# A change to a kernel

A Trainium2 kernel in raw Bass. Each change is traced through the code before it is run; then its result is given, and at the end why.

## The inputs

From the reference program:

~~~python
kernel_name = 'mk_flamingo_gated_d1_seqx_r4_48e99e'
~~~

The reference program's inputs, by name, type and shape:

~~~text
x: float32 [4, 1024, 256]
ctx_1024: float32 [4, 77, 256]
_lenS2: int32 [4]
g_xattn: float32 [1]
g_ffn: float32 [1]
L0_xattn_W: float32 [256, 256]
L0_xattn_b: float32 [256]
L0_ffn_router_w: float32 [8, 256]
L0_ffn_w_gate: float32 [8, 512, 256]
L0_ffn_w_up: float32 [8, 512, 256]
L0_ffn_w_down: float32 [8, 256, 512]
~~~

## The kernel

This version passes the check below. Parts that the changes do not touch are left out, as marked.

~~~python
import concourse.bass as bass
from concourse import mybir
from contextlib import ExitStack
F32 = mybir.dt.float32
F32R = mybir.dt.float32r
BF16 = mybir.dt.bfloat16
I32 = mybir.dt.int32
U32 = mybir.dt.uint32
ALU = mybir.AluOpType
ACT = mybir.ActivationFunctionType
AX = mybir.AxisListType
P = 128
BATCH, SEQ, D = 4, 1024, 256
CTX = 77
NE, HID, TOPK = 8, 512, 2
N = BATCH * SEQ
DC, HC = D // P, HID // P
G = 4
GROUPS = N // (G * P)
HALF = GROUPS // 2
NT = N // P
QT = SEQ // P
KR = 96
OW = D + NE
EPS = 1e-5
MASKED = -float(2 ** 100)
REGION = N + P
TILES = (TOPK * N - NE) // P + NE
SPARE = TILES - TOPK * N // P
ROW = D + 1 + NE
TOK, CW = D, D + 1
XR = 8
TURNS = (TILES - 2) // XR
DOWN = 2 * HID
HALVES, HW = DC, DOWN + HC // DC * D
CUTS = 4
PIECE = HALVES * HW // CUTS
EARLY = 6
def moe_flamingo(nc, x, xT, ctx_rows, ctxT, lens, g_x, g_f, w_rows, wT, b_row, b_col, router, weights, out):
    sorted_rows = nc.dram_tensor("sorted_rows", (NE * REGION + SPARE * P, ROW), F32, kind="Internal").ap()
    es = ExitStack()
    with es:
        def sb(name, shape, dt=F32, stack=es):
            return stack.enter_context(nc.sbuf_tensor(name, shape, dt))
        def pb(name, shape, stack):
            return stack.enter_context(nc.psum_tensor(name, shape, F32))
        def sem(name):
            return es.enter_context(nc.semaphore(name))
# ... lines 49 to 55 left out
        lo = ExitStack()
        raw = [sb(f"raw{h}", [P, NE, HW], F32, lo) for h in range(HALVES)]
        lo.close()
        w_low = [sb(f"w_low{h}", [P, NE * HW], F32R) for h in range(HALVES)]
        w_high0 = sb("w_high0", [P, NE * HW], F32R)
        a = ExitStack()
        xg = sb("xg", [P, 2, G, D], F32, a)
        x2 = sb("x2", [P, 2, G, D], F32, a)
        xTg = sb("xTg", [P, 2, DC, G * P], F32, a)
        pay = sb("pay", [P, 2, G, ROW], F32, a)
        kr = sb("kr", [KR, BATCH, D], F32, a)
        krT = sb("krT", [P, BATCH, DC, KR], F32, a)
        ctxT_sb = sb("ctxT_sb", [P, DC, BATCH * CTX], F32, a)
        w_sb = sb("w_sb", [P, DC, D], F32, a)
# ... lines 70 to 88 left out
        st1 = sb("st1", [P, G, 6], F32, a)
        mv1 = sb("mv1", [P, G, 2], F32, a)
        sm = sb("sm", [P, 2, G, CTX], F32, a)
        mx = sb("mx", [P, G], F32, a)
        ve = sb("ve", [P, 2, 2 * G], F32, a)
# ... lines 94 to 98 left out
        rt = sb("rt", [P, 2, 2 * G], F32, a)
        nb = sb("nb", [P, 2, G], F32, a)
        sr = sb("sr", [P, 2, G, NE], F32, a)
        ex = sb("ex", [P, 2, G, CTX], F32, a)
        rs = sb("rs", [P, 2, G], F32, a)
        eT = sb("eT", [CTX, G * P], F32, a)
        rg = sb("rg", [P, G], F32, a)
        rgt = sb("rgt", [P, G], F32, a)
# ... lines 107 to 109 left out
        st2 = sb("st2", [P, G, 6], F32, a)
# ... lines 111 to 132 left out
        J = sb("J", [1, TILES], F32, a)
# ... lines 134 to 142 left out
        before = sb("before", [1, TILES], F32, a)
        rel = sb("rel", [1, TILES], F32, a)
        rel128 = sb("rel128", [1, TILES], F32, a)
        S = pb("S", [P, 2, 512], a)
        ET = pb("ET", [P, 512], a)
        R = pb("R", [P, 512], a)
        O = pb("O", [P, G, 512], a)
# ... lines 150 to 156 left out
        XT = pb("XT", [P, 2, 512], es)
        GT = pb("GT", [P, 512], es)
        UP = pb("UP", [P, 512], es)
        HT = pb("HT", [P, 512], es)
        Y = pb("Y", [P, 2, 512], es)
# ... lines 162 to 177 left out
        var_ready = sem("var_ready")
        ln_ready = sem("ln_ready")
        rsqrt_ready = sem("rsqrt_ready")
# ... lines 181 to 185 left out
        expT_copied = sem("expT_copied")
        attn_ready = sem("attn_ready")
        attn_used = sem("attn_used")
        bias2_ready = sem("bias2_ready")
        rows_normed = sem("rows_normed")
# ... lines 191 to 214 left out
        passed_sp = sem("passed_sp")
        passed_pool = sem("passed_pool")
        passed_dve = sem("passed_dve")
        x_loaded = [sem(f"x_loaded{i}") for i in range(2)]
        xT_loaded = [sem(f"xT_loaded{i}") for i in range(2)]
        x2_stored = [sem(f"x2_stored{i}") for i in range(2)]
        scattered = [sem(f"scattered{i}") for i in range(2)]
        tile_loaded = [sem(f"tile_loaded{i}") for i in range(XR)]
        SCATTERED0 = 16 * TOPK * G
        X2_STORED0 = 16
        Y_READY0 = 2
        Y_ADDED0 = 16 * 2
        SMALL = 16 * (BATCH + 9)
        STEPS = 26
        def turns(eng, turn):
            with eng.Fori(0, HALF - 1) as i:
                turn(2 * i, 0, i, 2)
                turn(2 * i + 1, 1, i, 2)
            turn(GROUPS - 2, 0, HALF - 1, 1)
            turn(GROUPS - 1, 1, HALF - 1, 0)
        block = es.enter_context(nc.Block())
        @block.sync
        def _(sp):
            x_v = x.rearrange("(n p) d -> p n d", p=P)
            out_v = out[0:N, :].rearrange("(n p) d -> p n d", p=P)
            xT_v = xT.rearrange("(c p) n -> p c n", p=P)
            def load_x(g, r):
                sp.dma_start(xg[:, r], x_v[:, bass.ds(g * G, G), :]).then_inc(x_loaded[r], 16)
            def load_xT(g, r):
                sp.dma_start(xTg[:, r], xT_v[:, :, bass.ds(g * (G * P), G * P)]).then_inc(xT_loaded[r], 16)
            def load_weights(e, done):
                for h in range(HALVES):
                    sp.dma_start(raw[h][:, bass.ds(e, 1), :].rearrange("p e n -> p (e n)"),
                                 weights[bass.ds(e, 1), :, h].rearrange("e p n -> p (e n)")).then_inc(done, 16)
            def small(dst, src):
                sp.dma_start(dst, src).then_inc(small_loaded, 16)
            sp.sem_inc(x2_stored[0], X2_STORED0)
            sp.sem_inc(x2_stored[1], X2_STORED0)
            sp.wait_ge(kr_zeroed, 1)
            small(kr[0:CTX, :, :], ctx_rows.rearrange("b k d -> k b d"))
            for b in range(BATCH):
                small(kr[CTX:CTX + NE, b, :], router)
            small(graw[:, 0:1], g_x.to_broadcast([P, 1]))
            small(graw[:, 1:2], g_f.to_broadcast([P, 1]))
            small(lens_i[:], lens.to_broadcast([P, BATCH]))
            small(w_sb[:], w_rows.rearrange("(c p) d -> p c d", p=P))
            small(bcol[:], b_col)
            small(ctxT_sb[:], ctxT.rearrange("(c p) k -> p c k", p=P))
            small(wT_sb[:, :, 0:D], wT.rearrange("(c p) d -> p c d", p=P))
            small(brow[0:1, 0:D], b_row)
            for g in range(2):
                load_x(g, g)
                load_xT(g, g)
            def turn(k, r, i, behind):
                if behind > 1:
                    sp.wait_ge(scores_ready, k + 1)
                    load_xT(k + 2, r)
                sp.wait_ge(attn_used, k + 1)
                sp.dma_start(out_v[:, bass.ds(k * G, G), :], x2[:, r]).then_inc(x2_stored[r], 16)
                if behind > 1:
                    load_x(k + 2, r)
                    load_weights(k, raw_loaded)
            turns(sp, turn)
            for e in range(EARLY, NE):
                load_weights(e, raw_late)
            sp.wait_ge(tables_ready, 1)
            for e in range(NE):
                at = sp.value_load(pad_row[0:1, e:e + 1], min_val=0, max_val=NE * REGION - P)
                sp.dma_start(sorted_rows[bass.ds(at, P), :], pad_tile[:]).then_inc(pads_written, 16)
            sp.wait_ge(pads_written, 16 * NE)
            for r in range(2):
                sp.wait_ge(scattered[r], SCATTERED0 + 16 * TOPK * G * HALF)
                sp.wait_ge(x2_stored[r], 16 * HALF + X2_STORED0)
            sp.wait_ge(y_added, Y_ADDED0)
            def load_tile(j, s):
                at = sp.value_load(tile_row[0:1, bass.ds(j, 1)], min_val=0,
                                   max_val=NE * REGION + (SPARE - 1) * P)
                sp.dma_start(xt[:, s], sorted_rows[bass.ds(at, P), :]).then_inc(tile_loaded[s], 16)
            for s in range(XR):
                load_tile(s, s)
            with sp.Fori(1, TILES // XR) as i:
                for s in range(XR):
                    sp.wait_ge(y_added, 16 * (XR * i + s - XR + 1) + Y_ADDED0)
                    load_tile(XR * i + s, s)
            for j in range(TILES // XR * XR, TILES):
                sp.wait_ge(y_added, 16 * (j - XR + 1) + Y_ADDED0)
                load_tile(j, j % XR)
            sp.wait_ge(y_added, 16 * TILES + Y_ADDED0)
        @block.gpsimd
        def _(pool):
            nc.gpsimd.memset(ident[:], 1.0)
            nc.gpsimd.memset(tri[:], 1.0)
            nc.gpsimd.memset(ones[:], 1.0)
            nc.gpsimd.memset(pad_tile[:], 0.0)
            nc.gpsimd.memset(one8[:], 1.0).then_inc(pool_consts, 1)
            pool.wait_ge(pool_consts, 1)
            nc.gpsimd.affine_select(out=ident[:], in_=ident[:], pattern=[[-1, P]], compare_op=ALU.is_equal,
                                    fill=0.0, base=0, channel_multiplier=1)
            nc.gpsimd.affine_select(out=tri[:], in_=tri[:], pattern=[[1, P]], compare_op=ALU.is_gt,
                                    fill=0.0, base=0, channel_multiplier=-1)
            for ramp, step, count, by_partition in ((kpos, 1, CTX, 0), (qpos, P, QT, 1), (iota_e, 1, NE, 0),
                                                    (region, REGION, NE, 0), (J, 1, TILES, 0), (tok, P, NT, 1),
                                                    (need, CUTS, NE, 0)):
                nc.gpsimd.iota(ramp[:], [[step, count]], base=2 if ramp is need else 0,
                               channel_multiplier=by_partition,
                               allow_small_or_imprecise_dtypes=True).then_inc(pool_consts, 1)
            nc.gpsimd.iota(pad_tile[:, TOK:TOK + 1].bitcast(I32), [[1, 1]], base=N,
                           channel_multiplier=1).then_inc(pads_ready, 1)
            pool.wait_ge(pads_ready, 1)
            spare = sorted_rows[NE * REGION:, :].rearrange("(k p) c -> p k c", p=P)
            for r, tiles in enumerate(((0, SPARE // 2), (SPARE // 2, SPARE))):
                count = tiles[1] - tiles[0]
                nc.gpsimd.dma_start(spare[:, tiles[0]:tiles[1], :],
                                    pad_tile[:].unsqueeze(1).to_broadcast([P, count, ROW])
                                    ).then_inc(scattered[r], SCATTERED0)
            nc.gpsimd.dma_start(out[N:N + P, :], pad_tile[:, 0:D]).then_inc(y_added, Y_ADDED0)
            def turn(k, r, i, behind):
                pool.wait_ge(rows_normed, k + 1)
                pool.wait_ge(slots_ready, k + 1)
                pool.sem_inc(passed_pool)
                for t in range(G):
                    for e in range(TOPK):
                        nc.gpsimd.indirect_dma_start(
                            out=sorted_rows,
                            out_offset=bass.IndirectOffsetOnAxis(ap=slot[:, r, e, t:t + 1], axis=0),
                            in_=pay[:, r, t, :], in_offset=None).then_inc(scattered[r], 16)
            turns(pool, turn)
            def add(j, s):
                pool.wait_ge(y_ready, j + 1 + Y_READY0)
                pool.wait_ge(y_added, 16 * j + Y_ADDED0)
                pool.sem_inc(passed_pool)
                nc.gpsimd.indirect_dma_start(
                    out=out, out_offset=bass.IndirectOffsetOnAxis(ap=xt[:, s, TOK:TOK + 1].bitcast(I32), axis=0),
                    in_=y[:, s % 2, :], in_offset=None, compute_op=ALU.add).then_inc(y_added, 16)
            with pool.Fori(0, TILES // XR) as i:
                for s in range(XR):
                    add(XR * i + s, s)
            for j in range(TILES // XR * XR, TILES):
                add(j, j % XR)
        @block.scalar
        def _(act):
            act.sem_inc(y_ready, Y_READY0)
            act.wait_ge(small_loaded, SMALL)
            nc.scalar.activation(gates[:], graw[:], ACT.Tanh).then_inc(gates_ready, 1)
            nc.scalar.preload_act_table_set("natural_log_exp_and_others")
            for b in range(BATCH):
                act.wait_ge(krT_ready, b + 1)
                nc.scalar.copy(krT[:, b], O[:, b, 0:DC * KR].rearrange("p (c k) -> p c k", c=DC)).then_inc(krT_copied, 1)
            act.wait_ge(wr_ready, 1)
            nc.scalar.copy(brow[0:1, D:OW], R[0:1, 0:NE])
            nc.scalar.copy(wT_sb[:, :, D:OW], ET[:, 0:DC * NE].rearrange("p (c k) -> p c k", c=DC)).then_inc(wr_copied, 1)
            for b in range(BATCH):
                act.wait_ge(vw_ready, b + 1)
                nc.scalar.copy(vw[:, b], O[0:CTX, b, 0:OW]).then_inc(vw_copied, 1)
            def inverse_sqrt(k, r):
                act.wait_ge(var_ready, k + 2)
                nc.scalar.activation(lnv[:], ve[:, r], ACT.Ln).then_inc(ln_ready, 1)
                act.wait_ge(ln_ready, k + 2)
                nc.scalar.activation(rt0[:], lnv[:], ACT.Exp, scale=-0.5).then_inc(rsqrt_ready, 1)
            def exponentials(g, q):
                act.wait_ge(negmax_ready, g + 1)
                for t in range(G):
                    last = nc.scalar.activation(ex[:, q, t], sm[:, q, t], ACT.Exp, bias=nb[:, q, t:t + 1],
                                                scale=rt[:, 1 - q, t:t + 1], accum_out=rs[:, q, t:t + 1])
                last.then_inc(exp_ready, 1)
            def copy_expT(g):
                act.wait_ge(expT_ready, g + 1)
                nc.scalar.copy(eT[:], ET[0:CTX, :]).then_inc(expT_copied, 1)
            inverse_sqrt(-1, 1)
            exponentials(0, 0)
            copy_expT(0)
            def turn(k, r, i, behind):
                def norm(t):
                    return nc.scalar.activation(pay[:, r, t, 0:D], x2[:, r, t], ACT.Identity,
                                                bias=nmr2[:, r, t:t + 1], scale=rstd2[:, r, t:t + 1])
                inverse_sqrt(k, r)
                if behind > 0:
                    exponentials(k + 1, 1 - r)
                act.wait_ge(gap_ready, k + 1)
                nc.scalar.activation(ed[:], dl[:], ACT.Exp).then_inc(gap_exp_ready, 1)
                act.wait_ge(bias2_ready, k + 1)
                act.wait_ge(scattered[r], 16 * TOPK * G * i + SCATTERED0)
                norm(0)
                norm(1)
                if behind > 0:
                    copy_expT(k + 1)
                norm(2)
                norm(3)
                nc.scalar.copy(pay[:, r, :, TOK].bitcast(I32), tok[:, bass.ds(k * G, G)]).then_inc(rows_normed, 1)
            turns(act, turn)
            def cut_high(e, h, at, size):
                return nc.scalar.copy(w_high[h][:, bass.ds(e * HW + at, size)],
                                      raw[h][:, bass.ds(e, 1), at:at + size].rearrange("p e n -> p (e n)"))
            def cut_all_high(e):
                for h in range(HALVES):
                    last = cut_high(e, h, 0, HW)
                last.then_inc(weight_high, 1)
            act.wait_ge(raw_loaded, 16 * HALVES * EARLY)
            cut_all_high(0)
            def tile_highs(j, s):
                act.wait_ge(tileT_ready, j + 1)
                nc.scalar.copy(xtT[:, s % 2, 0], XT[:, s % 2, 0:D]).then_inc(tile_high, 1)
            def silu(j, s):
                act.wait_ge(gate_ready, j + 1)
                nc.scalar.activation(hid[:], GT[:], ACT.Silu).then_inc(silu_ready, 1)
            def hidden_highs(j):
                act.wait_ge(hiddenT_ready, j + 1)
                nc.scalar.copy(hT[:, 0], HT[:]).then_inc(hidden_high, 1)
            def weigh(j, s, e):
                act.wait_ge(down_ready, j + 1)
                act.wait_ge(y_added, 16 * (j - 1) + Y_ADDED0)
                nc.scalar.mul(y[:, s % 2], Y[:, s % 2, 0:D], xt[:, s, bass.ds(e + CW, 1)]).then_inc(y_ready, 1)
            act.wait_ge(tables_ready, 1)
            is_skewed = act.value_load(skewed[:], min_val=0, max_val=1)
            with act.If(is_skewed == 1):
                act.wait_ge(raw_late, 16 * HALVES * (NE - EARLY))
                for e in range(1, NE):
                    cut_all_high(e)
# ... lines 433 to 435 left out
            def turn(j, s, after=2, piece_of=None):
                hidden_highs(j)
                e = act.value_load(tile_expert[0:1, bass.ds(j, 1)], min_val=0, max_val=NE - 1)
                if after > 0:
                    silu(j + 1, s + 1)
                if after > 1:
                    tile_highs(j + 2, s + 2)
                if piece_of is not None:
                    with act.If(is_skewed == 0):
                        at = s % CUTS * PIECE
                        cut_high(piece_of, at // HW, at % HW, PIECE).then_inc(weight_high, 1)
                weigh(j, s, e)
            act.wait_ge(raw_late, 16 * HALVES * (NE - EARLY))
            with act.Fori(0, NE // 2 - 1) as i:
                for s in range(XR):
# ... lines 451 to 459 left out
        def _(dve):
            tt, ts, stt = nc.vector.tensor_tensor, nc.vector.tensor_scalar, nc.vector.scalar_tensor_tensor
            def per_expert(v):
                return v.unsqueeze(2).to_broadcast([P, G, NE])
            def per_tile(v):
                return v.unsqueeze(1).to_broadcast([P, G, NE])
            nc.vector.memset(kr[:], 0.0).then_inc(kr_zeroed, 1)
            nc.vector.memset(carry[:], 0.0)
            nc.vector.memset(ve[:], 1.0)
            nc.vector.memset(ones_row[:], 1.0).then_inc(setup_steps, 1)
            dve.wait_ge(setup_steps, 1)
            dve.wait_ge(small_loaded, SMALL)
# ... lines 472 to 479 left out
            for b in range(BATCH):
                ts(kr[:, b], kr[:, b], kmv[:, b, 0:1], None, ALU.subtract).then_inc(keys_centred, 1)
            nc.vector.tensor_copy(lens_f[:], lens_i[:]).then_inc(setup_steps, 1)
            dve.wait_ge(setup_steps, 4)
            dve.wait_ge(pool_consts, 8)
# ... lines 485 to 489 left out
            dve.wait_ge(gates_ready, 1)
            base = [0, 0]
            def mark(ins):
                base[1] += 1
                ins.then_inc(dve_steps, 1)
                return base[1]
            def after(step):
                dve.wait_ge(dve_steps, base[0] + step)
            def statistics(st, source):
                for t in range(G):
                    last = nc.vector.bn_stats(st[:, t], source[:, t])
                return last
            def aggregates(mv, st):
                dve.sem_inc(passed_dve)
                for t in range(G):
                    last = nc.vector.bn_aggr(mv[:, t], st[:, t])
                return last
            def variances(out_, mv):
                return ts(out_, mv[:, :, 1], EPS, float(D), ALU.add, ALU.mult)
            def masked_scores(g, q, b):
                dve.wait_ge(scores_ready, g + 1)
                for t in range(G):
                    last = stt(out=sm[:, q, t], in0=kmask[:, bass.ds(b * CTX, CTX)],
                               scalar=qmask[:, bass.ds(g * G + t, 1)],
                               in1=S[:, q, t * KR:t * KR + CTX], op0=ALU.mult, op1=ALU.add)
                return last
            def router_part(q):
                nc.vector.tensor_copy(
                    sr[:, q], S[:, q, 0:G * KR].rearrange("p (t k) -> p t k", t=G)[:, :, CTX:CTX + NE]
                ).then_inc(scores_free, 1)
            def refine(k, r):
                dve.wait_ge(rsqrt_ready, k + 2)
                after(mark(tt(out=rt0sq[:], in0=rt0[:], in1=rt0[:], op=ALU.mult)))
                after(mark(tt(out=rt0v[:], in0=rt0sq[:], in1=ve[:, r], op=ALU.mult)))
                after(mark(ts(rt0c[:], rt0v[:], -0.5, 1.5, ALU.mult, ALU.add)))
                return mark(tt(out=rt[:, r], in0=rt0c[:], in1=rt0[:], op=ALU.mult))
            def negated_maxima(q):
                stt(out=nb[:, q], in0=mx[:], scalar=-1.0, in1=rt[:, 1 - q, 0:G],
                    op0=ALU.mult, op1=ALU.mult).then_inc(negmax_ready, 1)
            dve.wait_ge(x_loaded[0], 16)
            after(mark(statistics(st1, xg[:, 0])))
            after(mark(aggregates(mv1, st1)))
            variances(ve[:, 1, 0:G], mv1).then_inc(var_ready, 1)
            scores0 = mark(masked_scores(0, 0, 0))
            router_part(0)
            after(scores0)
            nc.vector.tensor_reduce(mx[:], sm[:, 0], axis=AX.X, op=ALU.max)
            after(refine(-1, 1))
            negated_maxima(0)
            base[0] = base[1]
            first = base[0]
            def turn(k, r, i, behind):
                base[0], base[1] = k * STEPS + first, 0
                q, b1 = 1 - r, i + r
                dve.wait_ge(exp_ready, k + 1)
                inv = mark(nc.vector.reciprocal(rg[:], rs[:, r]))
                if behind > 0:
                    dve.wait_ge(x_loaded[q], 16 * (i + r) + 16)
                    stats1 = mark(statistics(st1, xg[:, q]))
                after(inv)
                factor = mark(ts(rgt[:], rg[:], gates[:, 0:1], None, ALU.mult))
                if behind > 0:
                    after(stats1)
                    moments1 = mark(aggregates(mv1, st1))
                after(factor)
                dve.wait_ge(x2_stored[r], 16 * i + X2_STORED0)
                dve.wait_ge(attn_ready, k + 1)
                tt(out=lg0[:], in0=O[:, :, D:OW], in1=per_expert(rgt[:]), op=ALU.mult)
                for t in range(G):
                    last = stt(out=x2[:, r, t], in0=O[:, t, 0:D], scalar=rgt[:, t:t + 1], in1=xg[:, r, t],
                               op0=ALU.mult, op1=ALU.add)
                last.then_inc(attn_used, 1)
                if behind > 0:
                    after(moments1)
                    variances(ve[:, r, 0:G], mv1)
                dve.wait_ge(attn_used, k + 1)
                stats2 = mark(statistics(st2, x2[:, r]))
                sums = mark(tt(out=lg1[:], in0=lg0[:], in1=sr[:, r], op=ALU.add))
                after(stats2)
                moments2 = mark(aggregates(mv2, st2))
                after(moments2)
                variances(ve[:, r, G:2 * G], mv2).then_inc(var_ready, 1)
                if behind > 0:
                    scores = mark(masked_scores(k + 1, q, b1))
                    router_part(q)
                    after(scores)
                    nc.vector.tensor_reduce(mx[:], sm[:, q], axis=AX.X, op=ALU.max)
                after(refine(k, r))
                if behind > 0:
                    negated_maxima(q)
                root = mark(ts(rstd2[:, r], rt[:, r, G:2 * G], float(D) ** 0.5, None, ALU.mult))
                after(root)
                logits = mark(tt(out=lg[:], in0=lg1[:], in1=per_expert(rstd2[:, r]), op=ALU.mult))
                stt(out=nmr2[:, r], in0=mv2[:, :, 0], scalar=-1.0, in1=rstd2[:, r],
                    op0=ALU.mult, op1=ALU.mult).then_inc(bias2_ready, 1)
                after(logits)
                dve.sem_inc(passed_dve)
                for t in range(G):
                    last = nc.vector.max(m8[:, t], lg[:, t])
                largest = mark(last)
                after(largest)
                tt(out=dl[:], in0=m8[:, :, 1], in1=m8[:, :, 0], op=ALU.subtract).then_inc(gap_ready, 1)
                for t in range(G):
                    last = nc.vector.max_index(mi[:, t], m8[:, t], lg[:, t])
                after(mark(last))
                for e in range(TOPK):
                    last = tt(out=oh[:, e], in0=per_tile(iota_e[:]), in1=per_expert(mi[:, :, e]), op=ALU.is_equal)
# ... lines 597 to 613 left out
                with nc.allow_low_precision(reason="whole numbers below 2**24, summed in float32"):
                    nc.vector.tensor_reduce(slot[:, r], po[:], axis=AX.X, op=ALU.add)
                after(first_w)
                second_w = mark(tt(out=wk[:, 1], in0=wk[:, 0], in1=ed[:], op=ALU.mult))
                dve.wait_ge(picks_ready, k + 1)
                counted = mark(nc.vector.tensor_reduce(npicks[:], picks[:].rearrange("p t e -> p e t"),
                                                       axis=AX.X, op=ALU.add))
                after(second_w)
                for e in range(TOPK):
                    last = tt(out=cw[:, e], in0=oh[:, e], in1=per_expert(wk[:, e]), op=ALU.mult)
                weighed = mark(last)
                after(counted)
                carried = mark(tt(out=carry[:], in0=carry[:], in1=npicks[:], op=ALU.add))
                after(weighed)
                tt(out=pay[:, r, :, CW:ROW], in0=cw[:, 0], in1=cw[:, 1], op=ALU.add).then_inc(slots_ready, 1)
                if behind > 0:
                    assert base[1] == STEPS, base[1]
            turns(dve, turn)
            done = [0]
            def step(ins):
                done[0] += 1
                ins.then_inc(table_steps, 1)
                dve.wait_ge(table_steps, done[0])
            dve.wait_ge(counts_ready, 1)
            nc.vector.tensor_copy(cnt[:], R[0:1, 0:NE])
            step(ts(nti[:], R[0:1, 0:NE], float(P - 1), None, ALU.add))
            tt(out=pad_row[:], in0=region[0:1, :], in1=cnt[:], op=ALU.add)
            step(nc.vector.tensor_single_scalar(nts[:], nti[:], P.bit_length() - 1, ALU.logical_shift_right))
            step(nc.vector.tensor_copy(ntf[:], nts[:]))
            step(nc.vector.tensor_tensor_scan(cum[:], one8[:], ntf[:], 0.0, ALU.mult, ALU.add))
            tt(out=start[:], in0=cum[:], in1=ntf[:], op=ALU.subtract)
            step(tt(out=past[:], in0=J[:].unsqueeze(2).to_broadcast([1, TILES, NE]),
# ... lines 646 to 657 left out
            def cut_low(e, h, at, size):
                return tt(out=w_low[h][:, bass.ds(e * HW + at, size)],
                          in0=raw[h][:, bass.ds(e, 1), at:at + size].rearrange("p e n -> p (e n)"),
                          in1=w_high[h][:, bass.ds(e * HW + at, size)].bitcast(F32), op=ALU.subtract)
            def cut_all_low(e):
                dve.wait_ge(weight_high, e + 1)
                for h in range(HALVES):
                    last = cut_low(e, h, 0, HW)
                last.then_inc(weight_low, 1)
            cut_all_low(0)
            def tile_lows(j, s):
                dve.wait_ge(tile_high, j + 1)
                tt(out=xtT[:, s % 2, 1], in0=XT[:, s % 2, 0:D], in1=xtT[:, s % 2, 0].bitcast(F32),
                   op=ALU.subtract).then_inc(tile_low, 1)
            def gate_up(j, s):
                dve.wait_ge(up_ready, j + 1)
                tt(out=hid[:], in0=hid[:], in1=UP[:], op=ALU.mult).then_inc(hidden_ready, 1)
            def hidden_lows(j):
                dve.wait_ge(hidden_high, j + 1)
                tt(out=hT[:, 1], in0=HT[:], in1=hT[:, 0].bitcast(F32), op=ALU.subtract).then_inc(hidden_low, 1)
# ... lines 678 to 685 left out
            def turn(j, s, after=2, piece_of=None):
                hidden_lows(j)
                if after > 1:
                    tile_lows(j + 2, s + 2)
                if after == 1:
                    dve.wait_ge(silu_ready, j + 2)
                if after > 0:
                    gate_up(j + 1, s + 1)
                if piece_of is not None:
                    with dve.If(is_skewed == 0):
                        dve.wait_ge(weight_high, j + 2)
                        at = s % CUTS * PIECE
                        last = cut_low(piece_of, at // HW, at % HW, PIECE)
                        if s % CUTS == CUTS - 1:
                            last.then_inc(weight_low, 1)
# ... lines 701 to 711 left out
        def _(pe):
            mm = nc.tensor.matmul
            pe.wait_ge(pool_consts, 2)
            for b in range(BATCH):
                pe.wait_ge(keys_centred, b + 1)
                for c in range(DC):
                    last = nc.tensor.transpose(O[:, b, c * KR:(c + 1) * KR], kr[:, b, c * P:(c + 1) * P],
                                               ident[0:KR, 0:KR])
                last.then_inc(krT_ready, 1)
            pe.wait_ge(krT_copied, BATCH)
            def scores(g, r, b):
                for t in range(G):
                    for c in range(DC):
                        last = mm(S[:, r, t * KR:(t + 1) * KR], xTg[:, r, c, t * P:(t + 1) * P],
                                  krT[:, bass.ds(b, 1), c, :].rearrange("p b k -> p (b k)"),
                                  start=(c == 0), stop=(c == DC - 1))
                last.then_inc(scores_ready, 1)
            pe.wait_ge(small_loaded, SMALL)
            routerT = krT[:, 0, :, CTX:CTX + NE]
            for dc in range(DC):
# ... lines 732 to 737 left out
            for g in range(2):
                pe.wait_ge(xT_loaded[g], 16)
                scores(g, g, 0)
            pe.wait_ge(wr_copied, 1)
            for b in range(BATCH):
                for c in range(DC):
                    mm(O[0:CTX, b, 0:OW], ctxT_sb[:, c, b * CTX:(b + 1) * CTX], wT_sb[:, c], start=(c == 0), stop=False)
                mm(O[0:CTX, b, 0:OW], ones_row[:], brow[:], start=False, stop=True).then_inc(vw_ready, 1)
            pe.wait_ge(vw_copied, BATCH)
            def transpose_exp(g, r):
                pe.wait_ge(exp_ready, g + 1)
                for t in range(G):
                    last = nc.tensor.transpose(ET[0:CTX, t * P:(t + 1) * P], ex[:, r, t], ident[:])
                last.then_inc(expT_ready, 1)
            def attention(g, b):
                pe.wait_ge(expT_copied, g + 1)
                for t in range(G):
                    last = mm(O[:, t, 0:OW], eT[:, t * P:(t + 1) * P],
                              vw[:, bass.ds(b, 1), :].rearrange("p b k -> p (b k)"), start=True, stop=True)
                last.then_inc(attn_ready, 1)
            transpose_exp(0, 0)
            attention(0, 0)
            def turn(k, r, i, behind):
                if behind > 0:
                    pe.wait_ge(expT_copied, k + 1)
                    transpose_exp(k + 1, 1 - r)
                if behind > 1:
                    pe.wait_ge(xT_loaded[r], 16 * i + 32)
                    pe.wait_ge(scores_free, k + 1)
                    scores(k + 2, r, i + 1)
                pe.wait_ge(picks_ready, k + 1)
                ranks = R[:, 0:G * NE].rearrange("p (t e) -> p t e", t=G)
                mm(ranks, ones[:], carry[:].unsqueeze(1).to_broadcast([P, G, NE]), start=True, stop=False)
                for t in range(G - 1):
                    mm(ranks[:, t + 1:G], ones[:], picks[:, t:t + 1].to_broadcast([P, G - 1 - t, NE]),
                       start=False, stop=False, skip_group_check=True)
                mm(ranks, tri[:], picks[:], start=False, stop=True).then_inc(ranks_ready, 1)
                if behind > 0:
                    pe.wait_ge(attn_used, k + 1)
                    attention(k + 1, i + r)
            turns(pe, turn)
            pe.wait_ge(slots_ready, GROUPS)
            mm(R[:, 0:NE], ones[:], carry[:], start=True, stop=True).then_inc(counts_ready, 1)
            def expert(j):
                return pe.value_load(tile_expert[0:1, bass.ds(j, 1)], min_val=0, max_val=NE - 1)
            def transpose_tile(s):
                for c in range(DC):
                    last = nc.tensor.transpose(XT[:, s % 2, c * P:(c + 1) * P], xt[:, s % XR, c * P:(c + 1) * P], ident[:])
                last.then_inc(tileT_ready, 1)
            parts = (w_high, w_low)
            HI_LO = ((0, 0), (0, 1), (1, 0))
            def first_layer(bank, s, e, k):
                for c in range(DC):
                    for n, (px, pw) in enumerate(HI_LO):
                        last = mm(bank[:], xtT[:, s % 2, px, c * P:(c + 1) * P],
                                  parts[pw][c][:, bass.ds(e * HW + k * HID, HID)],
                                  start=(c == 0 and n == 0), stop=(c == DC - 1 and n == 2))
                return last
            def gate(j, s, e):
                pe.wait_ge(tile_low, j + 1)
                first_layer(GT, s, e, 0).then_inc(gate_ready, 1)
            def up(j, s, e):
                first_layer(UP, s, e, 1).then_inc(up_ready, 1)
            def transpose_hidden(j, s):
                pe.wait_ge(hidden_ready, j + 1)
                for c in range(HC):
                    last = nc.tensor.transpose(HT[:, c * P:(c + 1) * P], hid[:, c * P:(c + 1) * P], ident[:])
                last.then_inc(hiddenT_ready, 1)
            def down(j, s, e):
                pe.wait_ge(hidden_low, j + 1)
                for px in range(2):
                    for c in range(HC):
                        for pw in range(2 - px):
                            last = mm(Y[:, s % 2, 0:D], hT[:, px, c * P:(c + 1) * P],
                                      parts[pw][c // (HC // DC)][:, bass.ds(e * HW + DOWN + c % (HC // DC) * D, D)],
                                      start=(px == 0 and c == 0 and pw == 0), stop=(px == 1 and c == HC - 1))
                last.then_inc(down_ready, 1)
            def turn(j, s, turns, e=None, e1=None, after=2):
                e2 = None
                transpose_hidden(j, s)
                if after > 0:
                    if e1 is None:
                        e1 = expert(j + 1)
                    gate(j + 1, s + 1, e1)
                if after > 1:
                    pe.wait_ge(tile_loaded[(s + 2) % XR], 16 * (turns + 1 + (s + 2) // XR))
                    transpose_tile(s + 2)
                if after > 0:
                    up(j + 1, s + 1, e1)
                if after > 1:
                    e2 = expert(j + 2)
                if e is None:
                    e = expert(j)
                down(j, s, e)
                return e1, e2
            pe.wait_ge(tables_ready, 1)
            e = expert(0)
            for j in range(2):
                pe.wait_ge(tile_loaded[j], 16)
                transpose_tile(j)
            gate(0, 0, e)
# ... lines 839 to 846 left out
def kernel(x, ctx_1024, _lenS2, g_xattn, g_ffn, L0_xattn_W, L0_xattn_b, L0_ffn_router_w, L0_ffn_w_gate,
# ... lines 848 to 851 left out
    rows = np.asarray(x).reshape(N, D)
    ctx = np.asarray(ctx_1024)
    W = np.asarray(L0_xattn_W)
    b = np.asarray(L0_xattn_b)
    def by_chunk(w):
        e, rows_, cols = w.shape
        return w.reshape(e, rows_ // P, P, cols).transpose(0, 2, 1, 3)
# ... lines 859 to 871 left out
    for name, a in laid_out.items():
        a = np.ascontiguousarray(a)
        arrays[f"in_{name}"] = a
        args.append(nc.dram_tensor(f"in_{name}", a.shape, mybir.dt.from_np(a.dtype), kind="ExternalInput").ap())
    args.append(nc.dram_tensor("out_rows", (N + P, D), F32, kind="ExternalOutput").ap())
# ... lines 877 to 880 left out
~~~

## The check

Each version is built for the chip and then run in the instruction-level simulator with its race detector on. The run must end, and the outputs must be finite and agree with the reference within bounds. A version can fail by a data race, a semaphore race, a deadlock, NaN or inf, wrong values, a read of memory that it has not written, or a refusal by the build. The simulator fills memory that was never written with NaN and refuses most reads of bytes that still belong to an earlier tile.

## Change 1, to the kernel above

~~~diff
--- before.py
+++ after.py
@@ -59,8 +59,7 @@
         w_low = [sb(f"w_low{h}", [P, NE * HW], F32R) for h in range(HALVES)]
         w_high0 = sb("w_high0", [P, NE * HW], F32R)
         a = ExitStack()
-        xg = sb("xg", [P, 2, G, D], F32, a)
-        x2 = sb("x2", [P, 2, G, D], F32, a)
+        xg = sb("xg", [P, 4 * G, D], F32, a)
         xTg = sb("xTg", [P, 2, DC, G * P], F32, a)
         pay = sb("pay", [P, 2, G, ROW], F32, a)
         kr = sb("kr", [KR, BATCH, D], F32, a)
@@ -222,6 +221,7 @@
         tile_loaded = [sem(f"tile_loaded{i}") for i in range(XR)]
         SCATTERED0 = 16 * TOPK * G
         X2_STORED0 = 16
+        NORMED0 = 2
         Y_READY0 = 2
         Y_ADDED0 = 16 * 2
         SMALL = 16 * (BATCH + 9)
@@ -232,14 +232,16 @@
                 turn(2 * i + 1, 1, i, 2)
             turn(GROUPS - 2, 0, HALF - 1, 1)
             turn(GROUPS - 1, 1, HALF - 1, 0)
+        def slot_of(r, i):
+            return (i % 2) * (2 * G) + r * G
         block = es.enter_context(nc.Block())
         @block.sync
         def _(sp):
             x_v = x.rearrange("(n p) d -> p n d", p=P)
             out_v = out[0:N, :].rearrange("(n p) d -> p n d", p=P)
             xT_v = xT.rearrange("(c p) n -> p c n", p=P)
-            def load_x(g, r):
-                sp.dma_start(xg[:, r], x_v[:, bass.ds(g * G, G), :]).then_inc(x_loaded[r], 16)
+            def load_x(g, r, i):
+                sp.dma_start(xg[:, bass.ds(slot_of(r, i), G)], x_v[:, bass.ds(g * G, G), :]).then_inc(x_loaded[r], 16)
             def load_xT(g, r):
                 sp.dma_start(xTg[:, r], xT_v[:, :, bass.ds(g * (G * P), G * P)]).then_inc(xT_loaded[r], 16)
             def load_weights(e, done):
@@ -250,6 +252,7 @@
                 sp.dma_start(dst, src).then_inc(small_loaded, 16)
             sp.sem_inc(x2_stored[0], X2_STORED0)
             sp.sem_inc(x2_stored[1], X2_STORED0)
+            sp.sem_inc(rows_normed, NORMED0)
             sp.wait_ge(kr_zeroed, 1)
             small(kr[0:CTX, :, :], ctx_rows.rearrange("b k d -> k b d"))
             for b in range(BATCH):
@@ -263,16 +266,20 @@
             small(wT_sb[:, :, 0:D], wT.rearrange("(c p) d -> p c d", p=P))
             small(brow[0:1, 0:D], b_row)
             for g in range(2):
-                load_x(g, g)
+                load_x(g, g, 0)
                 load_xT(g, g)
             def turn(k, r, i, behind):
                 if behind > 1:
+                    sp.wait_ge(x2_stored[r], 16 * i + X2_STORED0)
+                    sp.wait_ge(rows_normed, k - 1 + NORMED0)
+                    load_x(k + 2, r, i + 1)
                     sp.wait_ge(scores_ready, k + 1)
+                    sp.sem_inc(passed_sp)
                     load_xT(k + 2, r)
                 sp.wait_ge(attn_used, k + 1)
-                sp.dma_start(out_v[:, bass.ds(k * G, G), :], x2[:, r]).then_inc(x2_stored[r], 16)
-                if behind > 1:
-                    load_x(k + 2, r)
+                sp.sem_inc(passed_sp)
+                sp.dma_start(out_v[:, bass.ds(k * G, G), :], xg[:, bass.ds(slot_of(r, i), G)]).then_inc(x2_stored[r], 16)
+                if behind > 1:
                     load_weights(k, raw_loaded)
             turns(sp, turn)
             for e in range(EARLY, NE):
@@ -329,7 +336,7 @@
                                     ).then_inc(scattered[r], SCATTERED0)
             nc.gpsimd.dma_start(out[N:N + P, :], pad_tile[:, 0:D]).then_inc(y_added, Y_ADDED0)
             def turn(k, r, i, behind):
-                pool.wait_ge(rows_normed, k + 1)
+                pool.wait_ge(rows_normed, k + 1 + NORMED0)
                 pool.wait_ge(slots_ready, k + 1)
                 pool.sem_inc(passed_pool)
                 for t in range(G):
@@ -367,37 +374,39 @@
                 act.wait_ge(vw_ready, b + 1)
                 nc.scalar.copy(vw[:, b], O[0:CTX, b, 0:OW]).then_inc(vw_copied, 1)
             def inverse_sqrt(k, r):
-                act.wait_ge(var_ready, k + 2)
+                act.wait_ge(var_ready, k + 3)
                 nc.scalar.activation(lnv[:], ve[:, r], ACT.Ln).then_inc(ln_ready, 1)
-                act.wait_ge(ln_ready, k + 2)
+                act.wait_ge(ln_ready, k + 3)
                 nc.scalar.activation(rt0[:], lnv[:], ACT.Exp, scale=-0.5).then_inc(rsqrt_ready, 1)
-            def exponentials(g, q):
+            def exponentials(g, r):
                 act.wait_ge(negmax_ready, g + 1)
                 for t in range(G):
-                    last = nc.scalar.activation(ex[:, q, t], sm[:, q, t], ACT.Exp, bias=nb[:, q, t:t + 1],
-                                                scale=rt[:, 1 - q, t:t + 1], accum_out=rs[:, q, t:t + 1])
+                    last = nc.scalar.activation(ex[:, r, t], sm[:, r, t], ACT.Exp, bias=nb[:, r, t:t + 1],
+                                                scale=rt[:, r, t:t + 1], accum_out=rs[:, r, t:t + 1])
                 last.then_inc(exp_ready, 1)
             def copy_expT(g):
                 act.wait_ge(expT_ready, g + 1)
                 nc.scalar.copy(eT[:], ET[0:CTX, :]).then_inc(expT_copied, 1)
-            inverse_sqrt(-1, 1)
-            exponentials(0, 0)
-            copy_expT(0)
+            for g in range(2):
+                inverse_sqrt(g - 2, g)
+                exponentials(g, g)
+                copy_expT(g)
             def turn(k, r, i, behind):
                 def norm(t):
-                    return nc.scalar.activation(pay[:, r, t, 0:D], x2[:, r, t], ACT.Identity,
+                    rows = xg[:, bass.ds(slot_of(r, i) + t, 1), :].rearrange("p t d -> p (t d)")
+                    return nc.scalar.activation(pay[:, r, t, 0:D], rows, ACT.Identity,
                                                 bias=nmr2[:, r, t:t + 1], scale=rstd2[:, r, t:t + 1])
                 inverse_sqrt(k, r)
-                if behind > 0:
-                    exponentials(k + 1, 1 - r)
+                if behind > 1:
+                    exponentials(k + 2, r)
                 act.wait_ge(gap_ready, k + 1)
                 nc.scalar.activation(ed[:], dl[:], ACT.Exp).then_inc(gap_exp_ready, 1)
                 act.wait_ge(bias2_ready, k + 1)
                 act.wait_ge(scattered[r], 16 * TOPK * G * i + SCATTERED0)
                 norm(0)
                 norm(1)
-                if behind > 0:
-                    copy_expT(k + 1)
+                if behind > 1:
+                    copy_expT(k + 2)
                 norm(2)
                 norm(3)
                 nc.scalar.copy(pay[:, r, :, TOK].bitcast(I32), tok[:, bass.ds(k * G, G)]).then_inc(rows_normed, 1)
@@ -495,9 +504,11 @@
                 return base[1]
             def after(step):
                 dve.wait_ge(dve_steps, base[0] + step)
-            def statistics(st, source):
-                for t in range(G):
-                    last = nc.vector.bn_stats(st[:, t], source[:, t])
+            def rows(r, i, t):
+                return xg[:, bass.ds(slot_of(r, i) + t, 1), :].rearrange("p t d -> p (t d)")
+            def statistics(st, r, i):
+                for t in range(G):
+                    last = nc.vector.bn_stats(st[:, t], rows(r, i, t))
                 return last
             def aggregates(mv, st):
                 dve.sem_inc(passed_dve)
@@ -518,65 +529,66 @@
                     sr[:, q], S[:, q, 0:G * KR].rearrange("p (t k) -> p t k", t=G)[:, :, CTX:CTX + NE]
                 ).then_inc(scores_free, 1)
             def refine(k, r):
-                dve.wait_ge(rsqrt_ready, k + 2)
+                dve.wait_ge(rsqrt_ready, k + 3)
                 after(mark(tt(out=rt0sq[:], in0=rt0[:], in1=rt0[:], op=ALU.mult)))
                 after(mark(tt(out=rt0v[:], in0=rt0sq[:], in1=ve[:, r], op=ALU.mult)))
                 after(mark(ts(rt0c[:], rt0v[:], -0.5, 1.5, ALU.mult, ALU.add)))
                 return mark(tt(out=rt[:, r], in0=rt0c[:], in1=rt0[:], op=ALU.mult))
             def negated_maxima(q):
-                stt(out=nb[:, q], in0=mx[:], scalar=-1.0, in1=rt[:, 1 - q, 0:G],
+                stt(out=nb[:, q], in0=mx[:], scalar=-1.0, in1=rt[:, q, 0:G],
                     op0=ALU.mult, op1=ALU.mult).then_inc(negmax_ready, 1)
-            dve.wait_ge(x_loaded[0], 16)
-            after(mark(statistics(st1, xg[:, 0])))
-            after(mark(aggregates(mv1, st1)))
-            variances(ve[:, 1, 0:G], mv1).then_inc(var_ready, 1)
-            scores0 = mark(masked_scores(0, 0, 0))
-            router_part(0)
-            after(scores0)
-            nc.vector.tensor_reduce(mx[:], sm[:, 0], axis=AX.X, op=ALU.max)
-            after(refine(-1, 1))
-            negated_maxima(0)
-            base[0] = base[1]
-            first = base[0]
+            for g in range(2):
+                dve.wait_ge(x_loaded[g], 16)
+                after(mark(statistics(st1, g, 0)))
+                after(mark(aggregates(mv1, st1)))
+                variances(ve[:, g, 0:G], mv1).then_inc(var_ready, 1)
+                scores0 = mark(masked_scores(g, g, 0))
+                router_part(g)
+                after(scores0)
+                nc.vector.tensor_reduce(mx[:], sm[:, g], axis=AX.X, op=ALU.max)
+                after(refine(g - 2, g))
+                negated_maxima(g)
+            first = base[1]
             def turn(k, r, i, behind):
-                base[0], base[1] = k * STEPS + first, 0
-                q, b1 = 1 - r, i + r
+                base[0] = base[0] + base[1] if behind == 0 else k * STEPS + first
+                base[1] = 0
                 dve.wait_ge(exp_ready, k + 1)
                 inv = mark(nc.vector.reciprocal(rg[:], rs[:, r]))
-                if behind > 0:
-                    dve.wait_ge(x_loaded[q], 16 * (i + r) + 16)
-                    stats1 = mark(statistics(st1, xg[:, q]))
+                if behind > 1:
+                    dve.wait_ge(x_loaded[r], 16 * (i + 1) + 16)
+                    dve.sem_inc(passed_dve)
+                    stats1 = mark(statistics(st1, r, i + 1))
                 after(inv)
                 factor = mark(ts(rgt[:], rg[:], gates[:, 0:1], None, ALU.mult))
-                if behind > 0:
+                if behind > 1:
                     after(stats1)
                     moments1 = mark(aggregates(mv1, st1))
                 after(factor)
-                dve.wait_ge(x2_stored[r], 16 * i + X2_STORED0)
                 dve.wait_ge(attn_ready, k + 1)
                 tt(out=lg0[:], in0=O[:, :, D:OW], in1=per_expert(rgt[:]), op=ALU.mult)
                 for t in range(G):
-                    last = stt(out=x2[:, r, t], in0=O[:, t, 0:D], scalar=rgt[:, t:t + 1], in1=xg[:, r, t],
+                    last = stt(out=rows(r, i, t), in0=O[:, t, 0:D], scalar=rgt[:, t:t + 1], in1=rows(r, i, t),
                                op0=ALU.mult, op1=ALU.add)
                 last.then_inc(attn_used, 1)
-                if behind > 0:
+                if behind > 1:
                     after(moments1)
                     variances(ve[:, r, 0:G], mv1)
                 dve.wait_ge(attn_used, k + 1)
-                stats2 = mark(statistics(st2, x2[:, r]))
+                dve.sem_inc(passed_dve)
+                stats2 = mark(statistics(st2, r, i))
                 sums = mark(tt(out=lg1[:], in0=lg0[:], in1=sr[:, r], op=ALU.add))
                 after(stats2)
                 moments2 = mark(aggregates(mv2, st2))
                 after(moments2)
                 variances(ve[:, r, G:2 * G], mv2).then_inc(var_ready, 1)
-                if behind > 0:
-                    scores = mark(masked_scores(k + 1, q, b1))
-                    router_part(q)
+                if behind > 1:
+                    scores = mark(masked_scores(k + 2, r, i + 1))
+                    router_part(r)
                     after(scores)
-                    nc.vector.tensor_reduce(mx[:], sm[:, q], axis=AX.X, op=ALU.max)
+                    nc.vector.tensor_reduce(mx[:], sm[:, r], axis=AX.X, op=ALU.max)
                 after(refine(k, r))
-                if behind > 0:
-                    negated_maxima(q)
+                if behind > 1:
+                    negated_maxima(r)
                 root = mark(ts(rstd2[:, r], rt[:, r, G:2 * G], float(D) ** 0.5, None, ALU.mult))
                 after(root)
                 logits = mark(tt(out=lg[:], in0=lg1[:], in1=per_expert(rstd2[:, r]), op=ALU.mult))
@@ -626,8 +638,7 @@
                 carried = mark(tt(out=carry[:], in0=carry[:], in1=npicks[:], op=ALU.add))
                 after(weighed)
                 tt(out=pay[:, r, :, CW:ROW], in0=cw[:, 0], in1=cw[:, 1], op=ALU.add).then_inc(slots_ready, 1)
-                if behind > 0:
-                    assert base[1] == STEPS, base[1]
+                assert behind < 2 or base[1] == STEPS, base[1]
             turns(dve, turn)
             done = [0]
             def step(ins):
@@ -757,14 +768,15 @@
                 last.then_inc(attn_ready, 1)
             transpose_exp(0, 0)
             attention(0, 0)
+            transpose_exp(1, 1)
             def turn(k, r, i, behind):
-                if behind > 0:
-                    pe.wait_ge(expT_copied, k + 1)
-                    transpose_exp(k + 1, 1 - r)
                 if behind > 1:
                     pe.wait_ge(xT_loaded[r], 16 * i + 32)
                     pe.wait_ge(scores_free, k + 1)
                     scores(k + 2, r, i + 1)
+                if behind > 0:
+                    pe.wait_ge(attn_used, k + 1)
+                    attention(k + 1, i + r)
                 pe.wait_ge(picks_ready, k + 1)
                 ranks = R[:, 0:G * NE].rearrange("p (t e) -> p t e", t=G)
                 mm(ranks, ones[:], carry[:].unsqueeze(1).to_broadcast([P, G, NE]), start=True, stop=False)
@@ -772,9 +784,8 @@
                     mm(ranks[:, t + 1:G], ones[:], picks[:, t:t + 1].to_broadcast([P, G - 1 - t, NE]),
                        start=False, stop=False, skip_group_check=True)
                 mm(ranks, tri[:], picks[:], start=False, stop=True).then_inc(ranks_ready, 1)
-                if behind > 0:
-                    pe.wait_ge(attn_used, k + 1)
-                    attention(k + 1, i + r)
+                if behind > 1:
+                    transpose_exp(k + 2, r)
             turns(pe, turn)
             pe.wait_ge(slots_ready, GROUPS)
             mm(R[:, 0:NE], ones[:], carry[:], start=True, stop=True).then_inc(counts_ready, 1)
~~~

### Trace

1. Hunks in order.
 - Allocation: `xg` [P,2,G,D] and `x2` [P,2,G,D] become one `xg` [P,4*G,D].
 - `NORMED0 = 2`, and `slot_of(r, i)` giving slots 0, 4, 8, 12.
 - SP: `load_x` takes i and moves to the top of the turn behind `x2_stored` and `rows_normed` waits. `rows_normed` is preset to 2, `passed_sp` is incremented, and the store reads `xg`.
 - Pool: the `rows_normed` wait is raised by 2.
 - ACT: `var_ready`/`ln_ready` waits become k+3. The prelude covers two groups, `exponentials` and `copy_expT` run two groups ahead, and `norm` reads `xg`.
 - DVE: two-group prelude, `statistics` by slot, in-place attention sum, the `x2_stored` wait dropped, indices q→r, and a new `base` rule.
 - PE: `transpose_exp(1, 1)` in the prelude, `attention` before the ranks, `transpose_exp(k + 2, r)` last, and the `expT_copied` wait at the top removed.

2. Space. G*D*4 = 4096 bytes per group. Old: 8192 + 8192; new: 16 slots of 1024 bytes = 16384. The sum is unchanged, so later addresses in `a` stay put. What changes is which bytes hold rows still being stored.

3. Trip counts. N=4096, GROUPS=8, HALF=4. The loop runs i=0..2 (k=0..5), then turn(6,0,3,1) and turn(7,1,3,0). Slots: groups 0,1 at 0-7; 2,3 at 8-15; 4,5 at 0-7; 6,7 at 8-15.

4. DVE step base. Each prelude pass marks statistics, aggregates, scores and four refine steps: 7, so `first` = 14. A full turn has 26 as before. Turn 6 starts at 14+156 with three marks fewer, 23; turn 7 starts at `base[0] + base[1]`, which is 14+156+23. The numbers agree.

5. Can `load_x(k+2)` overwrite group k-2? SP waits `x2_stored[r]` at 16i+16, which is the store of iteration i-1, and `rows_normed` at k+1 with 2 preset, which is k-1 norms (groups 0..k-2). For k=4: 48 and 5, so groups 0..2 are normed. For k=0: 16 and 1, met by the presets. Closed for slot reuse between groups.

6. `rows_normed` now has two incrementers. SP's preset precedes its small loads, and ACT waits `small_loaded` first, so ACT's increments follow. Pool's first threshold is 3, which needs one real norm. No ambiguous wait. For `x_loaded[r]`, the next load on that semaphore follows `rows_normed`, which follows DVE's wait for the previous load; two are never in flight between waits.

7. ACT counts: `var_ready` gets 2 in the prelude and one per turn, so turn k needs k+3. `exponentials(k+2, r)` follows `negmax_ready` k+3. DVE turn k waits `exp_ready` k+1, so `sm`, `nb` and `rt` of parity r are free. But `exponentials(k)` now precedes norm(k-2): are `rstd2` and `nmr2` still safe to rewrite? They are written after `refine(k)`, whose `rsqrt_ready` k+3 comes from ACT turn k, past the norms of k-1. Safe.

8. PSUM. `transpose_exp(k+2)` overwrites `ET` after ACT copied k+1: `attention(k+1)` earlier in that PE turn waits `expT_copied` k+2. `eT` is rewritten after `expT_ready` k+3, raised behind `attention(k+1)`; TensorE matmuls complete in program order, as the Trainium skill's TensorE page states. `O` keeps `attn_used` k+1, and `S[:, r]` keeps `scores_free` k+1.

9. Deadlock? ACT's turn k stops at `copy_expT(k+2)` until PE ends turn k, which needs `picks_ready` k+1 from DVE turn k. The DVE path to that point needs `rsqrt_ready` and ranks, both given before ACT stops. SP's load for k+2 needs ACT turn k-2. No cycle among printed lines.

10. The removed wait: `dve.wait_ge(x2_stored[r], 16 * i + X2_STORED0)`. It ordered DVE turn 6 after the store of group 4, and turn 7 after group 5; ACT inherited that order. What replaces it? SP's wait stands under `behind > 1`, so its last values (k=4,5) are 48: the stores of groups 2 and 3. The stores of groups 4 and 5 are next awaited only in `sp.wait_ge(x2_stored[r], 16 * HALF + X2_STORED0)`, before the tile loads.

11. Who can write slots 0-7 before that? `w_low` and `w_high0` take 3*49152 = 147456 bytes; `w_high` needs a second 49152. The phase `a` buffers and a fourth full weight array cannot both fit: 196608 plus the printed `xg`, `xTg`, `pay`, `kr`, `krT`, `ctxT_sb` and `w_sb` (about 44700) exceeds 229376 bytes. So the second `w_high` half reuses bytes of `a`. Its declaration is in left-out lines (150 to 156 are the likely place), so its exact offset is not visible.

12. Its first writer: `act.wait_ge(raw_loaded, 16 * HALVES * EARLY)` then `cut_all_high(0)`, writing 6144 bytes at the start of `w_high[1]`. If that array starts at the base of `a`, the write hits slots 0-5: all of group 4 and half of group 5. Formerly those bytes were loaded `x`, read only by DVE, and `x2` began at 8192, beyond the write. Now the SP stores of groups 4 and 5 read them.

13. Does `raw_loaded` = 192 order those stores? The weight DMAs are issued after each store on the same queue, but the Trainium skill's DMA page says completion is not FIFO per issuing engine; only the store's own semaphore shows it finished. ACT's turns 6 and 7 wait on DVE and `scattered`, none of which follows `x2_stored` of groups 4,5. So the overwrite is unordered against the store's read.

14. Could the offset be elsewhere? The old version forbade an expert 0 write over `x2` (8192-16383) or over `pay`, whose last scatters ACT does not await. The base fits; so does a place over `xTg` from 16384, if other tile buffers come first. There the new version would be safe.

15. Forecast: counts, slots and PSUM order close. The riskiest access is `cut_all_high(0)` over slots 0-5 while groups 4 and 5 are being stored, the order lost with the dropped DVE wait. The base placement is the more natural reading, so a data race is the likeliest failure, with the hidden offset leaving real room for a pass.

Verdict before the run: it fails with a data race (chance of passing: 42 in 100).

### Result

The version failed with a semaphore race.

~~~text
SemaphoreRace: DVE (I-2461) waits for semaphore $156 x_loaded0 >= 16, which can be met by SP (I-69) (incremented it to 16) and also by SP (I-108) (incremented it to 32): on hardware the wait may pass after either.
~~~

## Trying a fix

The message says that DVE's first wait, `x_loaded0 >= 16`, can be met by SP's I-69, the load of group 0, or by I-108, which reaches 32: the load of group 2. The change moved `load_x(k + 2, r, i + 1)` ahead of the `attn_used` wait, which had followed DVE's use of group k. At k=0 the new waits ask `x2_stored[0]` for 16 and `rows_normed` for 1; the presets 16 and 2 already meet both. At k=1 they ask 16 and 2, so `x_loaded[1]` has the same slip. Step 6 overlooked that the presets satisfy these waits. The repair must put each load after the increments that DVE's earlier wait counts. An SP wait for `16 * i + 16` does so for both parities, and keeps the load early.

~~~diff
--- before.py
+++ after.py
@@ -271,4 +271,5 @@
             def turn(k, r, i, behind):
                 if behind > 1:
+                    sp.wait_ge(x_loaded[r], 16 * i + 16)
                     sp.wait_ge(x2_stored[r], 16 * i + X2_STORED0)
                     sp.wait_ge(rows_normed, k - 1 + NORMED0)
~~~

SP asks for 16, 32 and 48 per parity, each supplied by a load issued earlier, so no cycle arises and no count moves. The risk is a fault hidden behind this one, chiefly step 12's overwrite. There the stores' reads should precede the later weight writes on each ring, if both DMAs spread over the same engines, and `raw_loaded` at 192 counts those writes. A pass is likely, with the unseen lines as the remaining doubt. Chance of passing: 85 in 100.

The patched version passed the check.

The run confirms the cure on `x_loaded0`; a chip run was not made. "At k=1 they ask 16 and 2, so `x_loaded[1]` has the same slip" is false: SP's turn 0 has already passed `attn_used` at 1, which DVE raises after its prelude wait on `x_loaded[1]`. Only trip k=0 needed the wait. Nor must a repair go by the increments: an order after DVE's wait is enough as well, as `attn_used` shows at k=1. It gives up having groups 0 and 2 in flight together. No other printed place needs it.

## Why change 1 failed

For a wait for at least a count, an uncounted increment is safe when it is ordered after that wait or after the increments it counted. `attn_used` gave the first before the change; the patch gives the second. The Trainium skill's DMA page says why it matters: engines finish separately, so two loads in flight on one semaphore can fill the count early. A chip could take group 0's statistics from unlanded rows.

The trace in hindsight. Step 6 went wrong by letting `rows_normed` stand for DVE's progress, though step 5 had just found the k=0 waits "met by the presets". Running the first trip of `load_x(2, 0, 1)` against `dve.wait_ge(x_loaded[g], 16)` would have shown it.

Step 9 gave one wrong ground. PE raises `ranks_ready` only behind its wait for `picks_ready`, so the ranks of a turn cannot be among what DVE needs before it raises `picks_ready` in that turn. The step's finding of no cycle does not need them.

Steps 10 to 15 forecast `cut_all_high(0)` overwriting slots 0-5 during the stores of groups 4 and 5. The patched version adds only one SP wait and leaves those lines alone, yet no such race was reported. So in the simulator the base placement of step 12 or the missing order of step 13 does not hold; the pass does not say which, and "the more natural reading" was a guess about an offset not printed.

Step 13 was also too strong. Completion is not FIFO, but within one queue of one engine a later packet's write comes after an earlier packet's read. The stores and the weight loads behind them are issued by SP over 128 partitions. If both spread over the same engines, `raw_loaded` at 192 orders the stores' reads of `xg` before ACT's write. The simulator's pass does not settle the chip.

To carry over. When a DMA is moved ahead of a wait, find what still orders its increment after the consumer's wait for a lower count on the same semaphore, or after the increments which that wait counts. Run the first trips as well: a wait that a preset alone meets gives no such order.
